# Whole ViT-tower kernel in raw Bass: patch embedding, linearised diffuser over a reference Gram matrix, packed FFN attention, top-2 MoE, with hand-placed semaphores and a reused input buffer

A Trainium2 kernel in raw Bass, reviewed for correctness before it was run.

## The reference

~~~python
import numpy as np
import jax
import jax.numpy as jnp
def _softmax(x, axis=-1):
    return jax.nn.softmax(x, axis=axis)
def _gelu(x):
    return jax.nn.gelu(x, approximate=True)
def _silu(x):
    return jax.nn.silu(x)
def _sigmoid(x):
    return jax.nn.sigmoid(x)
def _layernorm(x, axis=-1, eps=1e-05):
    m = jnp.mean(x, axis=axis, keepdims=True)
    v = jnp.var(x, axis=axis, keepdims=True)
    return (x - m) / jnp.sqrt(v + eps)
def _scatter_add(tgt, idx, src, axis=0):
    return tgt.at[idx].add(src)
def _segment_sum(src, seg, n):
    return jax.ops.segment_sum(src, seg, n)
kernel_name = 'mk_vit_tower_postln_d1_tok_img768_r4_80e2cc'
def setup_inputs(seed: int=0):
    np.random.seed(seed)
    _w = jnp.asarray
    def _rec_inputs():
        import jax
        import jax.numpy as jnp
        _rk = jax.random.key(seed)
        x = -0.000222058 + 0.999998 * jax.random.normal(jax.random.fold_in(_rk, 1), (32, 3, 96, 96), jnp.float32)
        return x
    x = _rec_inputs()
    def _L0_tok_setup():
        import jax, jax.numpy as jnp
        import numpy as np
        KERNEL = 16
        C = 3
        H = 128
        B = 32
        IN_FEAT = C * KERNEL * KERNEL
        HIDDEN = 192
        key = jax.random.key(seed)
        k1, k2, k3 = jax.random.split(key, 3)
        x = jax.random.normal(k1, (B, C, H, H), dtype=jnp.float32)
        bound = float(np.sqrt(6.0 / IN_FEAT))
        W = jax.random.uniform(k2, (HIDDEN, IN_FEAT), dtype=jnp.float32, minval=-bound, maxval=bound)
        b = jnp.zeros((HIDDEN,), dtype=jnp.float32)
        return {'x': x, 'W': W, 'b': b}
    _L0_tok_all = _L0_tok_setup()
    _L0_tok_in = {k: v for k, v in _L0_tok_all.items() if k in ('W', 'b')}
    del _L0_tok_all
    def _L0_attn_setup():
        import jax, jax.numpy as jnp
        import numpy as np
        NB_REF = 10
        HEADS = 12
        STEPS = 3
        TAU = 0.5
        LN_EPS = 1e-05
        COS_EPS = 1e-08
        def _encoder(z, fc1_w, fc1_b, fc2_w, fc2_b):
            h = jax.nn.gelu(z @ fc1_w + fc1_b, approximate=False)
            return h @ fc2_w + fc2_b
        def _layernorm(z, g, b):
            mu = jnp.mean(z, axis=-1, keepdims=True)
            var = jnp.mean(jnp.square(z - mu), axis=-1, keepdims=True)
            return (z - mu) * jax.lax.rsqrt(var + LN_EPS) * g + b
        def _projector_mask(x, ref, fc1_w, fc1_b, fc2_w, fc2_b):
            ex = _encoder(x, fc1_w, fc1_b, fc2_w, fc2_b)
            er = _encoder(ref, fc1_w, fc1_b, fc2_w, fc2_b)
            nx = jnp.maximum(jnp.linalg.norm(ex, axis=-1), COS_EPS)
            nr = jnp.maximum(jnp.linalg.norm(er, axis=-1), COS_EPS)
            cos = jnp.einsum('bne,rne->bnr', ex, er) / (nx[:, :, None] * nr.T[None])
            c = (jnp.mean(cos, axis=2) + 1.0) / 2.0
            return (0.5 + 0.5 * jnp.tanh(25.0 * (c - TAU)))[:, :, None]
        def _diffuser(x, ref, qv_w, k_w, proj_w, proj_b, ln_g, ln_b):
            B, N, C = x.shape
            hd = C // HEADS
            scale = hd ** (-0.5)
            k = (ref @ k_w).reshape(NB_REF, N, HEADS, hd).transpose(0, 2, 1, 3)
            for _ in range(STEPS):
                qv = (x @ qv_w).reshape(B, N, 2, HEADS, hd).transpose(2, 0, 3, 1, 4)
                q, v = (qv[0], qv[1])
                attn = jnp.einsum('bhnd,rhmd->brhnm', q, k) * scale
                attn = jnp.einsum('brhnm,brhkm->brhnk', attn, attn)
                o = jnp.einsum('brhnk,bhkd->brhnd', attn, v)
                o = o.reshape(B, NB_REF, N, C)
                x = jnp.mean(o.transpose(0, 2, 3, 1), axis=-1)
                x = _layernorm(x @ proj_w + proj_b, ln_g, ln_b)
            return x
        key = jax.random.key(seed)
        ks = jax.random.split(key, 11)
        D, B, N = (192, 8, 197)
        s = 0.02
        return {'x': jax.random.normal(ks[0], (B + NB_REF, N, D), jnp.float32), 'qv_w': jax.random.normal(ks[1], (D, 2 * D), jnp.float32) * s, 'k_w': jax.random.normal(ks[2], (D, D), jnp.float32) * s, 'proj_w': jax.random.normal(ks[3], (D, D), jnp.float32) * s, 'proj_b': jnp.zeros((D,), jnp.float32), 'ln_g': jnp.ones((D,), jnp.float32), 'ln_b': jnp.zeros((D,), jnp.float32), 'fc1_w': jax.random.normal(ks[4], (D, D // 4), jnp.float32) * s, 'fc1_b': jnp.zeros((D // 4,), jnp.float32), 'fc2_w': jax.random.normal(ks[5], (D // 4, D // 8), jnp.float32) * s, 'fc2_b': jnp.zeros((D // 8,), jnp.float32)}
    _L0_attn_all = _L0_attn_setup()
    _L0_attn_in = {k: v for k, v in _L0_attn_all.items() if k in ('qv_w', 'k_w', 'proj_w', 'proj_b', 'ln_g', 'ln_b', 'fc1_w', 'fc1_b', 'fc2_w', 'fc2_b')}
    del _L0_attn_all
    def _L0_ffn_setup():
        import jax, jax.numpy as jnp
        import numpy as np
        DIM = 192
        HEADS = 12
        EXPERTS = 8
        HID = 768
        TOP_K = 2
        LN_EPS = 1e-05
        def _layer_norm(x, g, b):
            mu = x.mean(-1, keepdims=True)
            var = ((x - mu) ** 2).mean(-1, keepdims=True)
            return (x - mu) * jax.lax.rsqrt(var + LN_EPS) * g + b
        def _attention(x, qkv_w, qkv_b, proj_w, proj_b):
            B, N, C = x.shape
            hd = C // HEADS
            qkv = (x @ qkv_w + qkv_b).reshape(B, N, 3, HEADS, hd).transpose(2, 0, 3, 1, 4)
            q, k, v = (qkv[0], qkv[1], qkv[2])
            attn = jax.nn.softmax(jnp.einsum('bhnd,bhmd->bhnm', q, k) * hd ** (-0.5), axis=-1)
            o = jnp.einsum('bhnm,bhmd->bhnd', attn, v).transpose(0, 2, 1, 3).reshape(B, N, C)
            return o @ proj_w + proj_b
        def _moe_mlp(xn, gate_w, w1, b1, w2, b2):
            T = xn.shape[0]
            logits = xn @ gate_w
            top_logits, top_idx = jax.lax.top_k(logits, TOP_K)
            top_gates = jax.nn.softmax(top_logits, axis=-1)
            gates = jnp.zeros((T, EXPERTS), xn.dtype).at[jnp.arange(T)[:, None], top_idx].set(top_gates)
            h = jax.nn.gelu(jnp.einsum('td,edh->teh', xn, w1) + b1, approximate=False)
            y = jnp.einsum('teh,ehd->ted', h, w2) + b2
            return jnp.einsum('ted,te->td', y, gates)
        key = jax.random.key(seed)
        ks = jax.random.split(key, 16)
        s = 0.02
        return {'x': jax.random.normal(ks[0], (8, 196, DIM), jnp.float32), 'ln1_g': jnp.ones((DIM,), jnp.float32), 'ln1_b': jnp.zeros((DIM,), jnp.float32), 'qkv_w': jax.random.normal(ks[1], (DIM, 3 * DIM), jnp.float32) * s, 'qkv_b': jnp.zeros((3 * DIM,), jnp.float32), 'proj_w': jax.random.normal(ks[2], (DIM, DIM), jnp.float32) * s, 'proj_b': jnp.zeros((DIM,), jnp.float32), 'ln2_g': jnp.ones((DIM,), jnp.float32), 'ln2_b': jnp.zeros((DIM,), jnp.float32), 'gate_w': jax.random.normal(ks[3], (DIM, EXPERTS), jnp.float32) * s, 'w1': jax.random.normal(ks[4], (EXPERTS, DIM, HID), jnp.float32) * s, 'b1': jnp.zeros((EXPERTS, HID), jnp.float32), 'w2': jax.random.normal(ks[5], (EXPERTS, HID, DIM), jnp.float32) * s, 'b2': jnp.zeros((EXPERTS, DIM), jnp.float32)}
    _L0_ffn_all = _L0_ffn_setup()
    _L0_ffn_in = {k: v for k, v in _L0_ffn_all.items() if k in ('ln1_g', 'ln1_b', 'qkv_w', 'qkv_b', 'proj_w', 'proj_b', 'ln2_g', 'ln2_b', 'gate_w', 'w1', 'b1', 'w2', 'b2')}
    del _L0_ffn_all
    return {'x': x, 'L0_tok_W': _L0_tok_in['W'], 'L0_tok_b': _L0_tok_in['b'], 'L0_attn_qv_w': _L0_attn_in['qv_w'], 'L0_attn_k_w': _L0_attn_in['k_w'], 'L0_attn_proj_w': _L0_attn_in['proj_w'], 'L0_attn_proj_b': _L0_attn_in['proj_b'], 'L0_attn_ln_g': _L0_attn_in['ln_g'], 'L0_attn_ln_b': _L0_attn_in['ln_b'], 'L0_attn_fc1_w': _L0_attn_in['fc1_w'], 'L0_attn_fc1_b': _L0_attn_in['fc1_b'], 'L0_attn_fc2_w': _L0_attn_in['fc2_w'], 'L0_attn_fc2_b': _L0_attn_in['fc2_b'], 'L0_ffn_ln1_g': _L0_ffn_in['ln1_g'], 'L0_ffn_ln1_b': _L0_ffn_in['ln1_b'], 'L0_ffn_qkv_w': _L0_ffn_in['qkv_w'], 'L0_ffn_qkv_b': _L0_ffn_in['qkv_b'], 'L0_ffn_proj_w': _L0_ffn_in['proj_w'], 'L0_ffn_proj_b': _L0_ffn_in['proj_b'], 'L0_ffn_ln2_g': _L0_ffn_in['ln2_g'], 'L0_ffn_ln2_b': _L0_ffn_in['ln2_b'], 'L0_ffn_gate_w': _L0_ffn_in['gate_w'], 'L0_ffn_w1': _L0_ffn_in['w1'], 'L0_ffn_b1': _L0_ffn_in['b1'], 'L0_ffn_w2': _L0_ffn_in['w2'], 'L0_ffn_b2': _L0_ffn_in['b2']}
def reference(x, L0_tok_W, L0_tok_b, L0_attn_qv_w, L0_attn_k_w, L0_attn_proj_w, L0_attn_proj_b, L0_attn_ln_g, L0_attn_ln_b, L0_attn_fc1_w, L0_attn_fc1_b, L0_attn_fc2_w, L0_attn_fc2_b, L0_ffn_ln1_g, L0_ffn_ln1_b, L0_ffn_qkv_w, L0_ffn_qkv_b, L0_ffn_proj_w, L0_ffn_proj_b, L0_ffn_ln2_g, L0_ffn_ln2_b, L0_ffn_gate_w, L0_ffn_w1, L0_ffn_b1, L0_ffn_w2, L0_ffn_b2):
    import jax
    import jax.numpy as jnp
    def _L0_tok_ref(x, W, b):
        import jax, jax.numpy as jnp
        import numpy as np
        KERNEL = 16
        C = 3
        H = 128
        B = 32
        IN_FEAT = C * KERNEL * KERNEL
        HIDDEN = 192
        bsz, c, h, w = x.shape
        step = h // KERNEL
        p = x.reshape(bsz, c, step, KERNEL, step, KERNEL)
        p = p.transpose(0, 2, 4, 1, 3, 5)
        p = p.reshape(bsz, step * step, c * KERNEL * KERNEL)
        return jnp.einsum('blf,hf->blh', p, W) + b
    def _L0_attn_ref(x, qv_w, k_w, proj_w, proj_b, ln_g, ln_b, fc1_w, fc1_b, fc2_w, fc2_b):
        import jax, jax.numpy as jnp
        import numpy as np
        NB_REF = 10
        HEADS = 12
        STEPS = 3
        TAU = 0.5
        LN_EPS = 1e-05
        COS_EPS = 1e-08
        def _encoder(z, fc1_w, fc1_b, fc2_w, fc2_b):
            h = jax.nn.gelu(z @ fc1_w + fc1_b, approximate=False)
            return h @ fc2_w + fc2_b
        def _layernorm(z, g, b):
            mu = jnp.mean(z, axis=-1, keepdims=True)
            var = jnp.mean(jnp.square(z - mu), axis=-1, keepdims=True)
            return (z - mu) * jax.lax.rsqrt(var + LN_EPS) * g + b
        def _projector_mask(x, ref, fc1_w, fc1_b, fc2_w, fc2_b):
            ex = _encoder(x, fc1_w, fc1_b, fc2_w, fc2_b)
            er = _encoder(ref, fc1_w, fc1_b, fc2_w, fc2_b)
            nx = jnp.maximum(jnp.linalg.norm(ex, axis=-1), COS_EPS)
            nr = jnp.maximum(jnp.linalg.norm(er, axis=-1), COS_EPS)
            cos = jnp.einsum('bne,rne->bnr', ex, er) / (nx[:, :, None] * nr.T[None])
            c = (jnp.mean(cos, axis=2) + 1.0) / 2.0
            return (0.5 + 0.5 * jnp.tanh(25.0 * (c - TAU)))[:, :, None]
        def _diffuser(x, ref, qv_w, k_w, proj_w, proj_b, ln_g, ln_b):
            B, N, C = x.shape
            hd = C // HEADS
            scale = hd ** (-0.5)
            k = (ref @ k_w).reshape(NB_REF, N, HEADS, hd).transpose(0, 2, 1, 3)
            for _ in range(STEPS):
                qv = (x @ qv_w).reshape(B, N, 2, HEADS, hd).transpose(2, 0, 3, 1, 4)
                q, v = (qv[0], qv[1])
                attn = jnp.einsum('bhnd,rhmd->brhnm', q, k) * scale
                attn = jnp.einsum('brhnm,brhkm->brhnk', attn, attn)
                o = jnp.einsum('brhnk,bhkd->brhnd', attn, v)
                o = o.reshape(B, NB_REF, N, C)
                x = jnp.mean(o.transpose(0, 2, 3, 1), axis=-1)
                x = _layernorm(x @ proj_w + proj_b, ln_g, ln_b)
            return x
        xm, ref = (x[:-NB_REF], jax.lax.stop_gradient(x[-NB_REF:]))
        correct_m = _projector_mask(xm, ref, fc1_w, fc1_b, fc2_w, fc2_b)
        corrected = _diffuser(xm * correct_m, ref, qv_w, k_w, proj_w, proj_b, ln_g, ln_b)
        out = correct_m * corrected + (1.0 - correct_m) * xm
        return jnp.concatenate((out, ref), axis=0)
    def _L0_ffn_ref(x, ln1_g, ln1_b, qkv_w, qkv_b, proj_w, proj_b, ln2_g, ln2_b, gate_w, w1, b1, w2, b2):
        import jax, jax.numpy as jnp
        import numpy as np
        DIM = 192
        HEADS = 12
        EXPERTS = 8
        HID = 768
        TOP_K = 2
        LN_EPS = 1e-05
        def _layer_norm(x, g, b):
            mu = x.mean(-1, keepdims=True)
            var = ((x - mu) ** 2).mean(-1, keepdims=True)
            return (x - mu) * jax.lax.rsqrt(var + LN_EPS) * g + b
        def _attention(x, qkv_w, qkv_b, proj_w, proj_b):
            B, N, C = x.shape
            hd = C // HEADS
            qkv = (x @ qkv_w + qkv_b).reshape(B, N, 3, HEADS, hd).transpose(2, 0, 3, 1, 4)
            q, k, v = (qkv[0], qkv[1], qkv[2])
            attn = jax.nn.softmax(jnp.einsum('bhnd,bhmd->bhnm', q, k) * hd ** (-0.5), axis=-1)
            o = jnp.einsum('bhnm,bhmd->bhnd', attn, v).transpose(0, 2, 1, 3).reshape(B, N, C)
            return o @ proj_w + proj_b
        def _moe_mlp(xn, gate_w, w1, b1, w2, b2):
            T = xn.shape[0]
            logits = xn @ gate_w
            top_logits, top_idx = jax.lax.top_k(logits, TOP_K)
            top_gates = jax.nn.softmax(top_logits, axis=-1)
            gates = jnp.zeros((T, EXPERTS), xn.dtype).at[jnp.arange(T)[:, None], top_idx].set(top_gates)
            h = jax.nn.gelu(jnp.einsum('td,edh->teh', xn, w1) + b1, approximate=False)
            y = jnp.einsum('teh,ehd->ted', h, w2) + b2
            return jnp.einsum('ted,te->td', y, gates)
        B, N, C = x.shape
        x = x + _attention(_layer_norm(x, ln1_g, ln1_b), qkv_w, qkv_b, proj_w, proj_b)
        xn = _layer_norm(x, ln2_g, ln2_b).reshape(B * N, C)
        moe_out = _moe_mlp(xn, gate_w, w1, b1, w2, b2).reshape(B, N, C)
        return x + moe_out
    h = _L0_tok_ref(x, L0_tok_W, L0_tok_b)
    h = _layernorm(h + _L0_attn_ref(h, L0_attn_qv_w, L0_attn_k_w, L0_attn_proj_w, L0_attn_proj_b, L0_attn_ln_g, L0_attn_ln_b, L0_attn_fc1_w, L0_attn_fc1_b, L0_attn_fc2_w, L0_attn_fc2_b), axis=-1)
    h = _layernorm(h + _L0_ffn_ref(h, L0_ffn_ln1_g, L0_ffn_ln1_b, L0_ffn_qkv_w, L0_ffn_qkv_b, L0_ffn_proj_w, L0_ffn_proj_b, L0_ffn_ln2_g, L0_ffn_ln2_b, L0_ffn_gate_w, L0_ffn_w1, L0_ffn_b1, L0_ffn_w2, L0_ffn_b2), axis=-1)
    return h
_drawn_inputs = setup_inputs
def setup_inputs(seed=0):
    import zlib
    import numpy as np
    out = dict(_drawn_inputs(seed))
    spreads = {'L0_tok_b': (0.0, 0.1),
     'L0_attn_proj_b': (0.0, 0.1),
     'L0_attn_ln_g': (1.0, 0.2),
     'L0_attn_ln_b': (0.0, 0.1),
     'L0_attn_fc1_b': (0.0, 0.1),
     'L0_attn_fc2_b': (0.0, 0.1),
     'L0_ffn_ln1_g': (1.0, 0.6),
     'L0_ffn_ln1_b': (0.0, 0.8),
     'L0_ffn_qkv_b': (0.0, 0.456),
     'L0_ffn_proj_b': (0.0, 0.1),
     'L0_ffn_ln2_g': (1.0, 0.6),
     'L0_ffn_ln2_b': (0.0, 0.59),
     'L0_ffn_b1': (0.0, 0.73),
     'L0_ffn_b2': (0.0, 0.271)}
    factors = {'L0_ffn_qkv_w': 4.27, 'L0_ffn_proj_w': 2.823}
    for name, (base, spread) in spreads.items():
        noise = np.random.default_rng([zlib.crc32(name.encode()), seed]).standard_normal(out[name].shape)
        drawn = base * np.exp(spread * noise) if base else spread * noise
        out[name] = jnp.asarray(drawn.astype(out[name].dtype))
    for name, factor in factors.items():
        out[name] = (out[name] * factor).astype(out[name].dtype)
    return out
~~~

## The kernel

A first version; none has passed the check yet.

The kernel computes the full forward pass on one core in fp32, with tokens packed three images (108 rows) to a tile and eleven tiles in all. The diffuser's attention product is rewritten as q·G·(qᵀv) per head, where G is a block-diagonal Gram matrix of the reference keys folded into the query weight. The head-major reshape of the reference goes through a DRAM scratch. FFN attention pads each head to 32 rows, so that four row groups run side by side and extra rows carry the cross-image mask. The MoE runs densely over eight experts, with gates applied during PSUM evacuation, and the consumed `xT` buffer is reused for later intermediates.

~~~python
from contextlib import ExitStack
import concourse.bass as bass
from concourse import mybir
ALU = mybir.AluOpType
ACT = mybir.ActivationFunctionType
F32 = mybir.dt.float32
AX_X = mybir.AxisListType.X
B, N, C = 32, 36, 192
NREF = 10
BM = B - NREF
HEADS, HD = 12, 16
JB = 3
T = JB * N
NT = -(-B // JB)
NTOK = NT * T
MT = -(-BM // JB)
KF = 6
HF = C // 2
E1, E2 = C // 4, C // 8
STEPS = 3
EXP, HID = 8, 768
HJ = HID // 128
EPS = 1e-5
COS_EPS = 1e-8
FIRST_REF = BM * N - (MT - 1) * T
LAST = B * N - (NT - 1) * T
CHUNKS = [(0, 4), (4, 4), (8, 3)]
(V_TOKB, V_APB, V_ALG, V_ALB, V_L1G, V_L1B, V_FPB, V_L2G, V_L2B, V_VB) = range(10)
def vit_kernel(nc, d, out):
    with ExitStack() as ctx:
        def sb(name, shape, dt=F32):
            return ctx.enter_context(nc.sbuf_tensor(name, shape, dt))
        def sem(name):
            return ctx.enter_context(nc.semaphore(name))
        bank = [ctx.enter_context(nc.psum_tensor(f"bank{i}", [128, 512], F32)) for i in range(8)]
        xT = sb("xT", [128, NT, KF, T])
        tokw = sb("tokw", [128, KF, C])
        vecs = sb("vecs", [T, 10, C])
        fc1 = sb("fc1", [HF, 2, E1])
        fc1b = sb("fc1b", [E1, 1])
        fc2 = sb("fc2", [E1, E2])
        fc2b = sb("fc2b", [T, E2])
        kw = sb("kw", [HF, 2, C])
        wqv = sb("wqv", [HF, 2, 2 * C])
        wq = sb("wq", [HF, 2, C])
        wqT = sb("wqT", [HF, 2, C])
        wpa = sb("wpa", [HF, 2, C])
        wqkp = sb("wqkp", [HF, 2, 2, 384])
        wv2 = sb("wv2", [HF, 2, C])
        wpf = sb("wpf", [HF, 2, C])
        qkbm = sb("qkbm", [128, 2, 3, T])
        gate = sb("gate", [HF, 2, EXP])
        w1 = sb("w1", [HF, EXP, 2, HID])
        w2 = sb("w2", [128, EXP, HJ, C])
        b1 = sb("b1", [128, EXP, HJ])
        b2 = sb("b2", [EXP, C])
        ident = sb("ident", [T, T])
        sel = sb("sel", [T, 2, T])
        colm = sb("colm", [HF, JB, T])
        rowm = sb("rowm", [T, 4])
        bdm = sb("bdm", [HF, 2, HF])
        iota8 = sb("iota8", [T, 2, EXP])
        h = sb("h", [T, NT, C])
        hT = sb("hT", [HF, 2, NTOK])
        e1T = sb("e1T", [E1, NTOK])
        ex = sb("ex", [T, NT, E2])
        exs = sb("exs", [T, NT, E2])
        nrm = sb("nrm", [T, NT])
        rb = sb("rb", [T, E2])
        cosm = sb("cosm", [T, MT])
        th = sb("th", [T, MT])
        mask = sb("mask", [T, MT])
        omask = sb("omask", [T, MT])
        kref = sb("kref", [T, 4, C])
        gbd = sb("gbd", [HF, 2, HF])
        epsc = sb("epsc", [128, 1])
        xs = sb("xs", [T, NT, C])
        xTs = sb("xTs", [HF, 2, 2, T])
        spare = xT[:].rearrange("p t k n -> p (t k n)")
        qp = spare[0:T, 0:384].rearrange("p (b c) -> p b c", b=2)
        vm = spare[0:T, 384:1536].rearrange("p (b f j c) -> p b f j c", b=2, f=2, j=JB)
        qTm = spare[0:HF, 1536:2832].rearrange("p (b f j c) -> p b f j c", b=2, f=2, j=JB)
        osb = spare[0:T, 2832:3600].rearrange("p (b c) -> p b c", b=4)
        oc = spare[0:T, 3600:4368].rearrange("p (b c) -> p b c", b=4)
        rm = sb("rm", [HF, 2, JB, HF])
        ocT = sb("ocT", [HF, 2, T])
        ln_in = sb("ln_in", [T, C])
        stats = sb("stats", [T, 6])
        mv = sb("mv", [T, 2])
        std = sb("std", [T, 1])
        rstd = sb("rstd", [T, 1])
        lnt = sb("lnt", [T, C])
        h1 = xs
        x1 = sb("x1", [T, 2, C])
        x1T = sb("x1T", [HF, 2, T])
        qkT = sb("qkT", [128, 2, 3, T])
        v2 = sb("v2", [T, C])
        s_max = sb("s_max", [T, HEADS])
        prob = spare[0:T, 0:HEADS * T].rearrange("p (u m) -> p u m", u=HEADS)
        psm = sb("psm", [T, HEADS])
        prec = sb("prec", [T, HEADS])
        probT = spare[0:T, HEADS * T:2 * HEADS * T].rearrange("p (u m) -> p u m", u=HEADS)
        ao = sb("ao", [T, C])
        aoT = sb("aoT", [HF, 2, T])
        base = h
        xn = sb("xn", [T, 2, C])
        xnT = hT
        lg = sb("lg", [T, NT, EXP])
        m1 = sb("m1", [T, NT, EXP])
        m2 = sb("m2", [T, NT, EXP])
        lt = sb("lt", [T, NT, EXP])
        gts = sb("gts", [T, NT, EXP])
        vv = sb("vv", [T, 6, NT])
        gT = spare[0:EXP, 5500:5500 + NT * T].rearrange("p (t n) -> p t n", t=NT)
        hidT = spare[:, 0:2 * HJ * 4 * T].rearrange("p (b j n) -> p b j n", b=2, j=HJ)
        scratch = nc.dram_tensor("scratch", [MT, JB * HEADS * N * HD], F32, kind="Internal").ap()
        x_in = [sem(f"x_in{t}") for t in range(NT)]
        early_in = sem("early_in")
        attn_in = sem("attn_in")
        ffn_in = sem("ffn_in")
        exp_in = [sem(f"exp_in{e}") for e in range(EXP)]
        oc_loaded = [sem(f"oc_loaded{i}") for i in range(4)]
        S = {}
        for name in ("eps_ready tok_psum h_ready hT_psum hT_ready e1_psum e1_ready ex_psum sq_ready nrm_ready "
                     "exn_ready rb_psum cos_ready th_ready mask_ready k_psum k_ready g_psum g_ready wqg_psum wqg_ready "
                     "xs_ready xT_psum xT_ready qT_psum qv_psum qp_ready vm_ready qTm_ready r_psum rm_ready o_psum "
                     "o_ready o_stored ocT_psum ocT_ready y_psum y_read var_ready std_ready "
                     "x1_ready x1T_psum x1T_ready qk_psum qk_ready v_psum v_ready s_psum s_shifted p_exp p_ready "
                     "pT_psum pT_ready ao_psum ao_ready aoT_psum aoT_ready pr_psum xn_ready xnT_psum xnT_ready "
                     "lg_psum gex_in gex_ready gts_ready gT_psum gT_ready b2_psum b2_read hid_psum hid_ready ye_psum ye_read "
                     "out_ready out_stored dve_chain").split():
            S[name] = sem(name)
        block = ctx.enter_context(nc.Block())
        NI = STEPS * MT
        EARLY = ["tokw", "vecs", "fc1", "fc1b", "fc2", "fc2b", "ident", "sel", "rowm", "kw", "wqT", "bdm"]
        DIFF = ["wq", "wqv", "colm", "wpa"]
        FFN = ["wqkp", "wv2", "wpf", "qkbm", "gate", "b1", "b2", "iota8"]
        tiles = dict(tokw=tokw, vecs=vecs, fc1=fc1, fc1b=fc1b, fc2=fc2, fc2b=fc2b, ident=ident, sel=sel, rowm=rowm,
                     kw=kw, wqT=wqT, bdm=bdm, wq=wq, wqv=wqv, colm=colm, wpa=wpa, wqkp=wqkp, wv2=wv2, wpf=wpf,
                     qkbm=qkbm, gate=gate, b1=b1, b2=b2, iota8=iota8)
        @block.sync
        def _(sp):
            sp.dma_start(tokw[:], d["tokw"]).then_inc(early_in, 16)
            for t in range(2):
                sp.dma_start(xT[:, t], d["xT"][t]).then_inc(x_in[t], 16)
            for name in EARLY[1:]:
                sp.dma_start(tiles[name][:], d[name]).then_inc(early_in, 16)
            for t in range(2, NT):
                sp.dma_start(xT[:, t], d["xT"][t]).then_inc(x_in[t], 16)
            for name in DIFF:
                sp.dma_start(tiles[name][:], d[name]).then_inc(attn_in, 16)
            for name in FFN:
                sp.dma_start(tiles[name][:], d[name]).then_inc(ffn_in, 16)
            for e in range(EXP):
                sp.dma_start(w1[:, e], d["w1"][e]).then_inc(exp_in[e], 16)
                sp.dma_start(w2[:, e], d["w2"][e]).then_inc(exp_in[e], 16)
            for i in range(NI):
                t = i % MT
                sp.wait_ge(S["o_ready"], i + 1)
                for j in range(JB):
                    sp.dma_start(scratch[t].rearrange("(j h n d) -> j n h d", j=JB, h=HEADS, n=N)[j],
                                 osb[j * N:(j + 1) * N, i % 4].rearrange("p (h d) -> p h d", h=HEADS)
                                 ).then_inc(S["o_stored"], 16)
                sp.wait_ge(S["o_stored"], 16 * JB * (i + 1))
                if i >= 4:
                    sp.wait_ge(S["ocT_psum"], i - 3)
                sp.dma_start(oc[:, i % 4], scratch[t].rearrange("(p c) -> p c", p=T)).then_inc(oc_loaded[i % 4], 16)
            out_tiles = out.rearrange("b n c -> (b n) c")
            for t in range(NT):
                rows = T if t < NT - 1 else LAST
                sp.wait_ge(S["out_ready"], t + 1)
                sp.dma_start(out_tiles[t * T:t * T + rows], h1[0:rows, t]).then_inc(S["out_stored"], 16)
            sp.wait_ge(S["out_stored"], 16 * NT)
        @block.tensor
        def _(pe):
            def mm(o, l, r, start=True, stop=True):
                return nc.tensor.matmul(o, l, r, start=start, stop=stop)
            def turn(o, i):
                for f in range(2):
                    last = nc.tensor.transpose(o[:, f, :], i[:, f * HF:(f + 1) * HF], ident[:])
                return last
            def halves(b):
                return bank[b][0:HF, 0:2 * T].rearrange("p (f t) -> p f t", f=2)
            pe.wait_ge(early_in, 16 * len(EARLY))
            for t in range(NT + 1):
                if t < NT:
                    pe.wait_ge(x_in[t], 16)
                    if t >= 2:
                        pe.wait_ge(S["h_ready"], t - 1)
                    for k in range(KF):
                        last = mm(bank[t % 2][0:T, 0:C], xT[:, t, k, :], tokw[:, k, :], k == 0, k == KF - 1)
                    last.then_inc(S["tok_psum"], 1)
                if t >= 1:
                    pe.wait_ge(S["h_ready"], t)
                    if t >= 3:
                        pe.wait_ge(S["hT_ready"], t - 2)
                    turn(halves(2 + (t - 1) % 2), h[:, t - 1]).then_inc(S["hT_psum"], 1)
            for c, (t0, n) in enumerate(CHUNKS):
                pe.wait_ge(S["hT_ready"], t0 + n)
                for k in range(2):
                    last = mm(bank[4 + c][0:E1, 0:n * T], fc1[:, k, :], hT[:, k, t0 * T:(t0 + n) * T], k == 0, k == 1)
                last.then_inc(S["e1_psum"], 1)
            for i in range(4):
                t = MT - 1 + i
                for k in range(2):
                    last = mm(bank[i][0:T, 0:C], hT[:, k, t * T:(t + 1) * T], kw[:, k, :], k == 0, k == 1)
                last.then_inc(S["k_psum"], 1)
            pe.wait_ge(S["e1_ready"], len(CHUNKS))
            for t in range(NT):
                last = mm(bank[7][0:T, t * E2:(t + 1) * E2], e1T[:, t * T:(t + 1) * T], fc2[:])
            last.then_inc(S["ex_psum"], 1)
            pe.wait_ge(S["k_ready"], 4)
            for f in range(2):
                for i in range(4):
                    rows = T if i < 3 else LAST
                    a = kref[0:rows, i, f * HF:(f + 1) * HF]
                    last = mm(bank[2][0:HF, f * HF:(f + 1) * HF], a, a, i == 0, i == 3)
            last.then_inc(S["g_psum"], 1)
            pe.wait_ge(S["g_ready"], 1)
            for k in range(2):
                for f in range(2):
                    last = mm(bank[3][0:HF, k * C + f * HF:k * C + (f + 1) * HF],
                              wqT[:, f, k * HF:(k + 1) * HF], gbd[:, f, :])
            last.then_inc(S["wqg_psum"], 1)
            pe.wait_ge(S["exn_ready"], 1)
            for i in range(4):
                rows = T if i < 3 else LAST
                last = mm(bank[6][0:T, 0:E2], sel[0:rows, int(i > 0), :], ex[0:rows, MT - 1 + i, :], i == 0, i == 3)
            last.then_inc(S["rb_psum"], 1)
            pe.wait_ge(attn_in, 16 * len(DIFF))
            pe.wait_ge(S["wqg_ready"], 1)
            for i in range(NI + 5):
                if i < NI:
                    pe.wait_ge(S["xs_ready"], i + 1)
                    if i >= 1:
                        pe.wait_ge(S["xT_ready"], i)
                    turn(halves(0), xs[:, i % MT]).then_inc(S["xT_psum"], 1)
                if 1 <= i <= NI:
                    q = i - 1
                    pe.wait_ge(S["qp_ready"], q + 1)
                    pe.wait_ge(S["vm_ready"], q + 1)
                    if q >= 1:
                        pe.wait_ge(S["rm_ready"], q)
                    for f in range(2):
                        last = mm(bank[3 + f][0:HF, 0:JB * HF], qp[:, q % 2, f * HF:(f + 1) * HF], vm[:, q % 2, f].rearrange("p j c -> p (j c)"))
                    last.then_inc(S["r_psum"], 1)
                if i < NI:
                    pe.wait_ge(S["xT_ready"], i + 1)
                    if i >= 1:
                        pe.wait_ge(S["qTm_ready"], i)
                        pe.wait_ge(S["vm_ready"], i)
                    for f in range(2):
                        for k in range(2):
                            last = mm(bank[1][0:HF, f * T:(f + 1) * T], wq[:, k, f * HF:(f + 1) * HF], xTs[:, i % 2, k, :], k == 0, k == 1)
                    last.then_inc(S["qT_psum"], 1)
                    for k in range(2):
                        last = mm(bank[2][0:T, 0:2 * C], xTs[:, i % 2, k, :], wqv[:, k, :], k == 0, k == 1)
                    last.then_inc(S["qv_psum"], 1)
                if 1 <= i <= NI:
                    q = i - 1
                    pe.wait_ge(S["rm_ready"], q + 1)
                    pe.wait_ge(S["qTm_ready"], q + 1)
                    if q >= 1:
                        pe.wait_ge(S["o_ready"], q)
                    for f in range(2):
                        for j in range(JB):
                            last = mm(bank[5][0:T, f * HF:(f + 1) * HF], qTm[:, q % 2, f, j, :], rm[:, f, j, :], j == 0, j == JB - 1)
                    last.then_inc(S["o_psum"], 1)
                if i >= 5:
                    q = i - 5
                    pe.wait_ge(oc_loaded[q % 4], 16 * (q // 4 + 1))
                    turn(halves(6), oc[:, q % 4]).then_inc(S["ocT_psum"], 1)
                    pe.wait_ge(S["ocT_ready"], q + 1)
                    if q >= 1:
                        pe.wait_ge(S["y_read"], q)
                    for k in range(2):
                        last = mm(bank[7][0:T, 0:C], ocT[:, k, :], wpa[:, k, :], k == 0, k == 1)
                    last.then_inc(S["y_psum"], 1)
            pe.wait_ge(ffn_in, 16 * len(FFN))
            def after_attention(t):
                pe.wait_ge(S["ao_ready"], t + 1)
                turn(halves(0), ao[:]).then_inc(S["aoT_psum"], 1)
                pe.wait_ge(S["aoT_ready"], t + 1)
                for k in range(2):
                    last = mm(bank[7][0:T, 0:C], aoT[:, k, :], wpf[:, k, :], k == 0, k == 1)
                last.then_inc(S["pr_psum"], 1)
                pe.wait_ge(S["xn_ready"], t + 1)
                turn(halves(0), xn[:, t % 2]).then_inc(S["xnT_psum"], 1)
                pe.wait_ge(S["xnT_ready"], t + 1)
            for t in range(NT):
                pe.wait_ge(S["x1_ready"], t + 1)
                turn(halves(0), x1[:, t % 2]).then_inc(S["x1T_psum"], 1)
                pe.wait_ge(S["x1T_ready"], t + 1)
                for a in range(2):
                    for g in range(3):
                        for k in range(2):
                            last = mm(bank[5 + a][:, g * T:(g + 1) * T], wqkp[:, k, a, g * 128:(g + 1) * 128], x1T[:, k, :], k == 0, k == 1)
                last.then_inc(S["qk_psum"], 1)
                for k in range(2):
                    last = mm(bank[7][0:T, 0:C], x1T[:, k, :], wv2[:, k, :], k == 0, k == 1)
                last.then_inc(S["v_psum"], 1)
                pe.wait_ge(S["qk_ready"], t + 1)
                for g in range(3):
                    for r in range(4):
                        rows = slice(32 * r, 32 * r + 32)
                        last = mm(bank[1 + r][0:T, g * T:(g + 1) * T], qkT[rows, 0, g, :], qkT[rows, 1, g, :])
                last.then_inc(S["s_psum"], 1)
                pe.wait_ge(S["p_exp"], t + 1)
                for r in range(4):
                    for g in range(3):
                        last = nc.tensor.transpose(bank[1 + r][0:T, g * T:(g + 1) * T], prob[:, 3 * r + g, :], ident[:])
                    last.then_inc(S["pT_psum"], 1)
                pe.wait_ge(S["pT_ready"], 4 * (t + 1))
                pe.wait_ge(S["v_ready"], t + 1)
                for hh in range(HEADS):
                    last = mm(bank[0][0:T, hh * HD:(hh + 1) * HD], probT[:, hh, :], v2[:, hh * HD:(hh + 1) * HD])
                last.then_inc(S["ao_psum"], 1)
                after_attention(t)
            for t in range(NT):
                for k in range(2):
                    last = mm(bank[0][0:T, t * EXP:(t + 1) * EXP], xnT[:, k, t * T:(t + 1) * T], gate[:, k, :], k == 0, k == 1)
            last.then_inc(S["lg_psum"], 1)
            pe.wait_ge(S["gts_ready"], 1)
            for t in range(NT):
                last = nc.tensor.transpose(bank[1 + t // 4][0:EXP, (t % 4) * T:(t % 4 + 1) * T], gts[:, t, :], ident[:])
            last.then_inc(S["gT_psum"], 1)
            pe.wait_ge(S["gT_ready"], 1)
            for t in range(NT):
                if t >= 2:
                    pe.wait_ge(S["b2_read"], t - 1)
                mm(bank[6 + t % 2][0:T, 0:C], gT[:, t, :], b2[:]).then_inc(S["b2_psum"], 1)
            def second(i):
                e, (t0, n) = i // 3, CHUNKS[i % 3]
                pe.wait_ge(S["hid_ready"], HJ * (i + 1))
                for u in range(n):
                    y = e * NT + t0 + u
                    if y < 2:
                        pe.wait_ge(S["b2_read"], NT)
                    else:
                        pe.wait_ge(S["ye_read"], y - 1)
                    for j in range(HJ):
                        last = mm(bank[6 + y % 2][0:T, 0:C], hidT[:, i % 2, j, u * T:(u + 1) * T], w2[:, e, j, :], j == 0, j == HJ - 1)
                    last.then_inc(S["ye_psum"], 1)
            for i in range(3 * EXP + 1):
                if i < 3 * EXP:
                    e, (t0, n) = i // 3, CHUNKS[i % 3]
                    if i % 3 == 0:
                        pe.wait_ge(exp_in[e], 32)
                    for j in range(HJ):
                        m = i * HJ + j
                        if m >= 4:
                            pe.wait_ge(S["hid_ready"], m - 3)
                        for k in range(2):
                            last = mm(bank[2 + m % 4][:, 0:n * T], w1[:, e, k, j * 128:(j + 1) * 128], xnT[:, k, t0 * T:(t0 + n) * T], k == 0, k == 1)
                        last.then_inc(S["hid_psum"], 1)
                if i >= 1:
                    second(i - 1)
        @block.scalar
        def _(act):
            def copy(o, i):
                return nc.scalar.activation(o, i, ACT.Copy)
            def halves(b):
                return bank[b][0:HF, 0:2 * T].rearrange("p (f t) -> p f t", f=2)
            act.wait_ge(S["eps_ready"], 1)
            for t in range(NT):
                act.wait_ge(S["hT_psum"], t + 1)
                copy(hT[:, :, t * T:(t + 1) * T], halves(2 + t % 2)).then_inc(S["hT_ready"], 1)
            for c, (t0, n) in enumerate(CHUNKS):
                act.wait_ge(S["e1_psum"], c + 1)
                nc.scalar.activation(e1T[:, t0 * T:(t0 + n) * T], bank[4 + c][0:E1, 0:n * T], ACT.Gelu, bias=fc1b[:, 0:1]).then_inc(S["e1_ready"], 1)
            for i in range(4):
                act.wait_ge(S["k_psum"], i + 1)
                src = bank[i][0:T, 0:C]
                if i == 0:
                    nc.scalar.activation(kref[:, i, :], src, ACT.Copy, scale=rowm[:, 3:4]).then_inc(S["k_ready"], 1)
                else:
                    copy(kref[:, i, :], src).then_inc(S["k_ready"], 1)
            act.wait_ge(S["sq_ready"], 1)
            nc.scalar.activation(nrm[:], nrm[:], ACT.Sqrt).then_inc(S["nrm_ready"], 1)
            act.wait_ge(S["cos_ready"], 1)
            nc.scalar.activation(th[:], cosm[:], ACT.Tanh, scale=12.5).then_inc(S["th_ready"], 1)
            def sqrt_var(n):
                act.wait_ge(S["var_ready"], n)
                nc.scalar.activation(std[:], mv[:, 1:2], ACT.Sqrt, bias=epsc[0:T, 0:1]).then_inc(S["std_ready"], 1)
            for i in range(NI + 5):
                if i < NI:
                    act.wait_ge(S["xT_psum"], i + 1)
                    if i >= 2:
                        act.wait_ge(S["qv_psum"], i - 1)
                    copy(xTs[:, i % 2], halves(0)).then_inc(S["xT_ready"], 1)
                    act.wait_ge(S["qv_psum"], i + 1)
                    if i >= 2:
                        act.wait_ge(S["r_psum"], i - 1)
                    copy(qp[:, i % 2], bank[2][0:T, 0:C]).then_inc(S["qp_ready"], 1)
                    for j in range(JB):
                        last = nc.scalar.activation(vm[:, i % 2, :, j, :], bank[2][0:T, C:2 * C].rearrange("p (f c) -> p f c", f=2), ACT.Copy, scale=rowm[:, j:j + 1])
                    last.then_inc(S["vm_ready"], 1)
                if 1 <= i <= NI:
                    q = i - 1
                    act.wait_ge(S["o_psum"], q + 1)
                    if q >= 4:
                        act.wait_ge(S["o_stored"], 16 * JB * (q - 3))
                    copy(osb[:, q % 4], bank[5][0:T, 0:C]).then_inc(S["o_ready"], 1)
                if i >= 5:
                    q = i - 5
                    act.wait_ge(S["ocT_psum"], q + 1)
                    if q >= 1:
                        act.wait_ge(S["y_psum"], q)
                    copy(ocT[:], halves(6)).then_inc(S["ocT_ready"], 1)
                    sqrt_var(q + 1)
            n_ln = NI
            for t in range(NT):
                sqrt_var(n_ln + 1)
                sqrt_var(n_ln + 2)
                n_ln += 2
                act.wait_ge(S["x1T_psum"], t + 1)
                copy(x1T[:], halves(0)).then_inc(S["x1T_ready"], 1)
                act.wait_ge(S["v_psum"], t + 1)
                copy(v2[:], bank[7][0:T, 0:C]).then_inc(S["v_ready"], 1)
                act.wait_ge(S["s_shifted"], t + 1)
                nc.scalar.activation(prob, prob, ACT.Exp, scale=float(HD) ** -0.5).then_inc(S["p_exp"], 1)
                for r in (1, 3):
                    act.wait_ge(S["pT_psum"], 4 * t + r + 1)
                    copy(probT[:, 3 * r:3 * r + 3, :].rearrange("p a b -> p (a b)"), bank[1 + r][0:T, 0:3 * T]).then_inc(S["pT_ready"], 1)
                act.wait_ge(S["aoT_psum"], t + 1)
                copy(aoT[:], halves(0)).then_inc(S["aoT_ready"], 1)
                sqrt_var(n_ln + 1)
                n_ln += 1
                act.wait_ge(S["xnT_psum"], t + 1)
                copy(xnT[:, :, t * T:(t + 1) * T], halves(0)).then_inc(S["xnT_ready"], 1)
            act.wait_ge(S["gex_in"], 1)
            nc.scalar.activation(vv[:, 3, :], vv[:, 2, :], ACT.Exp).then_inc(S["gex_ready"], 1)
            act.wait_ge(S["gT_psum"], 1)
            for c, (t0, n) in enumerate(CHUNKS):
                last = copy(gT[:, t0:t0 + n, :].rearrange("p a b -> p (a b)"), bank[1 + c][0:EXP, 0:n * T])
            last.then_inc(S["gT_ready"], 1)
            for i in range(3 * EXP):
                e, (t0, n) = i // 3, CHUNKS[i % 3]
                if i >= 2:
                    act.wait_ge(S["ye_psum"], ((i - 2) // 3) * NT + CHUNKS[(i - 2) % 3][0] + CHUNKS[(i - 2) % 3][1])
                for j in range(HJ):
                    m = i * HJ + j
                    act.wait_ge(S["hid_psum"], m + 1)
                    nc.scalar.activation(hidT[:, i % 2, j, 0:n * T], bank[2 + m % 4][:, 0:n * T], ACT.Gelu, bias=b1[:, e, j:j + 1]).then_inc(S["hid_ready"], 1)
            for t in range(NT):
                sqrt_var(n_ln + 1)
                n_ln += 1
        @block.vector
        def _(dve):
            V = nc.vector
            chain = [0]
            n_ln = [0]
            def link(ins):
                chain[0] += 1
                ins.then_inc(S["dve_chain"], 1)
                dve.wait_ge(S["dve_chain"], chain[0])
            def vec(v):
                return vecs[:, v, :]
            def layernorm(o, x, gain=None, shift=None):
                link(V.bn_stats(stats[:], x))
                n_ln[0] += 1
                V.bn_aggr(mv[:], stats[:]).then_inc(S["var_ready"], 1)
                dve.wait_ge(S["var_ready"], n_ln[0])
                dve.wait_ge(S["std_ready"], n_ln[0])
                link(V.reciprocal(rstd[:], std[:]))
                if gain is None:
                    return V.tensor_scalar(o, x, mv[:, 0:1], rstd[:, 0:1], ALU.subtract, ALU.mult)
                link(V.tensor_scalar(lnt[:], x, mv[:, 0:1], rstd[:, 0:1], ALU.subtract, ALU.mult))
                link(V.tensor_tensor(lnt[:], lnt[:], vec(gain), ALU.mult))
                return V.tensor_tensor(o, lnt[:], vec(shift), ALU.add)
            V.memset(epsc[:], EPS).then_inc(S["eps_ready"], 1)
            dve.wait_ge(early_in, 16 * len(EARLY))
            for t in range(NT):
                dve.wait_ge(S["tok_psum"], t + 1)
                V.tensor_tensor(h[:, t], bank[t % 2][0:T, 0:C], vec(V_TOKB), ALU.add).then_inc(S["h_ready"], 1)
            dve.wait_ge(S["ex_psum"], 1)
            link(V.tensor_tensor(ex[:], bank[7][0:T, 0:NT * E2].rearrange("p (t e) -> p t e", t=NT),
                                 fc2b[:, None, :].broadcast_to([T, NT, E2]), ALU.add))
            link(V.tensor_tensor(exs[:], ex[:], ex[:], ALU.mult))
            V.tensor_reduce(nrm[:], exs[:], AX_X, ALU.add).then_inc(S["sq_ready"], 1)
            dve.wait_ge(S["g_psum"], 1)
            V.tensor_tensor(gbd[:], bank[2][0:HF, 0:C].rearrange("p (f c) -> p f c", f=2),
                            bdm[:, 1:2, :].broadcast_to([HF, 2, HF]), ALU.mult).then_inc(S["g_ready"], 1)
            dve.wait_ge(S["wqg_psum"], 1)
            dve.wait_ge(attn_in, 16 * len(DIFF))
            V.tensor_copy(wqv[:, :, 0:C], bank[3][0:HF, 0:2 * C].rearrange("p (k c) -> p k c", k=2)).then_inc(S["wqg_ready"], 1)
            dve.wait_ge(S["nrm_ready"], 1)
            link(V.tensor_scalar(nrm[:], nrm[:], COS_EPS, None, ALU.max))
            link(V.reciprocal(nrm[:], nrm[:]))
            V.tensor_tensor(ex[:], ex[:], nrm[:, :, None].broadcast_to([T, NT, E2]), ALU.mult).then_inc(S["exn_ready"], 1)
            dve.wait_ge(S["rb_psum"], 1)
            dve.wait_ge(S["exn_ready"], 1)
            link(V.tensor_copy(rb[:], bank[6][0:T, 0:E2]))
            link(V.tensor_tensor(exs[:, 0:MT], ex[:, 0:MT], rb[:, None, :].broadcast_to([T, MT, E2]), ALU.mult))
            V.tensor_reduce(cosm[:], exs[:, 0:MT], AX_X, ALU.add).then_inc(S["cos_ready"], 1)
            dve.wait_ge(S["th_ready"], 1)
            link(V.tensor_scalar(mask[:], th[:], 0.5, 0.5, ALU.mult, ALU.add))
            link(V.tensor_scalar(omask[:], mask[:], -1.0, 1.0, ALU.mult, ALU.add))
            for t in range(MT):
                V.tensor_scalar(xs[:, t], h[:, t], mask[:, t:t + 1], None, ALU.mult).then_inc(S["xs_ready"], 1)
            for i in range(NI + 5):
                if i < NI:
                    dve.wait_ge(S["qT_psum"], i + 1)
                    if i >= 2:
                        dve.wait_ge(S["o_psum"], i - 1)
                    for f in range(2):
                        last = V.tensor_tensor(qTm[:, i % 2, f], bank[1][0:HF, f * T:(f + 1) * T][:, None, :].broadcast_to([HF, JB, T]), colm[:], ALU.mult)
                    last.then_inc(S["qTm_ready"], 1)
                if 1 <= i <= NI:
                    q = i - 1
                    dve.wait_ge(S["r_psum"], q + 1)
                    if q >= 1:
                        dve.wait_ge(S["o_psum"], q)
                    for f in range(2):
                        last = V.tensor_tensor(rm[:, f], bank[3 + f][0:HF, 0:JB * HF].rearrange("p (j c) -> p j c", j=JB),
                                               bdm[:, 0:1, :].broadcast_to([HF, JB, HF]), ALU.mult)
                    last.then_inc(S["rm_ready"], 1)
                if i >= 5:
                    q = i - 5
                    dve.wait_ge(S["y_psum"], q + 1)
                    V.tensor_tensor(ln_in[:], bank[7][0:T, 0:C], vec(V_APB), ALU.add).then_inc(S["y_read"], 1)
                    dve.wait_ge(S["y_read"], q + 1)
                    if q < NI - MT:
                        dve.wait_ge(S["xT_psum"], q + 1)
                    layernorm(xs[:, q % MT], ln_in[:], V_ALG, V_ALB).then_inc(S["xs_ready"], 1)
            dve.wait_ge(S["xs_ready"], MT + NI)
            dve.wait_ge(ffn_in, 16 * len(FFN))
            for t in range(NT):
                if t < MT:
                    link(V.tensor_scalar(ln_in[:], xs[:, t], mask[:, t:t + 1], None, ALU.mult))
                    link(V.scalar_tensor_tensor(out=ln_in[:], in0=h[:, t], scalar=omask[:, t:t + 1], in1=ln_in[:], op0=ALU.mult, op1=ALU.add))
                    link(V.tensor_tensor(ln_in[:], ln_in[:], h[:, t], ALU.add))
                if t >= MT:
                    link(V.tensor_scalar(ln_in[:], h[:, t], 2.0, None, ALU.mult))
                if t == MT - 1:
                    link(V.tensor_tensor(lnt[:], h[:, t], h[:, t], ALU.add))
                    link(V.tensor_scalar(lnt[:], lnt[:], rowm[:, 3:4], None, ALU.mult))
                    link(V.scalar_tensor_tensor(out=ln_in[:], in0=ln_in[:], scalar=rowm[:, 0:1], in1=lnt[:], op0=ALU.mult, op1=ALU.add))
                link(layernorm(h1[:, t], ln_in[:]))
                if t >= 2:
                    dve.wait_ge(S["x1T_psum"], t - 1)
                layernorm(x1[:, t % 2], h1[:, t], V_L1G, V_L1B).then_inc(S["x1_ready"], 1)
                dve.wait_ge(S["x1_ready"], t + 1)
                dve.wait_ge(S["qk_psum"], t + 1)
                for a in range(2):
                    last = V.tensor_tensor(qkT[:, a].rearrange("p g t -> p (g t)"), bank[5 + a][:, 0:3 * T], qkbm[:, a].rearrange("p g t -> p (g t)"), ALU.add)
                last.then_inc(S["qk_ready"], 1)
                dve.wait_ge(S["s_psum"], t + 1)
                for r in range(4):
                    last = V.tensor_reduce(s_max[:, 3 * r:3 * r + 3], bank[1 + r][0:T, 0:3 * T].rearrange("p (u m) -> p u m", u=3), AX_X, ALU.max)
                link(last)
                for r in range(4):
                    last = V.tensor_tensor(prob[:, 3 * r:3 * r + 3, :], bank[1 + r][0:T, 0:3 * T].rearrange("p (u m) -> p u m", u=3),
                                           s_max[:, 3 * r:3 * r + 3, None].broadcast_to([T, 3, T]), ALU.subtract)
                last.then_inc(S["s_shifted"], 1)
                dve.wait_ge(S["p_exp"], t + 1)
                link(V.tensor_reduce(psm[:], prob, AX_X, ALU.add))
                link(V.reciprocal(prec[:], psm[:]))
                for r in (0, 2):
                    dve.wait_ge(S["pT_psum"], 4 * t + r + 1)
                    V.tensor_copy(probT[:, 3 * r:3 * r + 3, :].rearrange("p a b -> p (a b)"), bank[1 + r][0:T, 0:3 * T]).then_inc(S["pT_ready"], 1)
                dve.wait_ge(S["ao_psum"], t + 1)
                link(V.tensor_tensor(ao[:].rearrange("p (u m) -> p u m", u=HEADS), bank[0][0:T, 0:C].rearrange("p (u m) -> p u m", u=HEADS),
                                     prec[:, :, None].broadcast_to([T, HEADS, HD]), ALU.mult))
                V.tensor_tensor(ao[:], ao[:], vec(V_VB), ALU.add).then_inc(S["ao_ready"], 1)
                dve.wait_ge(S["pr_psum"], t + 1)
                link(V.tensor_tensor(ln_in[:], bank[7][0:T, 0:C], vec(V_FPB), ALU.add))
                link(V.tensor_tensor(ln_in[:], ln_in[:], h1[:, t], ALU.add))
                V.tensor_tensor(base[:, t], ln_in[:], h1[:, t], ALU.add)
                if t >= 2:
                    dve.wait_ge(S["xnT_psum"], t - 1)
                layernorm(xn[:, t % 2], ln_in[:], V_L2G, V_L2B).then_inc(S["xn_ready"], 1)
                dve.wait_ge(S["xn_ready"], t + 1)
            dve.wait_ge(S["lg_psum"], 1)
            link(V.tensor_copy(lg[:], bank[0][0:T, 0:NT * EXP].rearrange("p (t e) -> p t e", t=NT)))
            def wide(v):
                return v[:, :, None].broadcast_to([T, NT, EXP])
            def rows8(k):
                return iota8[:, k:k + 1, :].broadcast_to([T, NT, EXP])
            for n, m in ((0, m1), (1, m2)):
                link(V.tensor_reduce(vv[:, n, :], lg[:], AX_X, ALU.max))
                link(V.tensor_tensor(m[:], lg[:], wide(vv[:, n, :]), ALU.is_equal))
                link(V.tensor_tensor(lt[:], m[:], rows8(1), ALU.mult))
                link(V.tensor_reduce(vv[:, 4, :], lt[:], AX_X, ALU.min))
                link(V.tensor_tensor(m[:], rows8(1), wide(vv[:, 4, :]), ALU.is_equal))
                if n == 0:
                    link(V.tensor_scalar(lt[:], m[:], -3.0e38, None, ALU.mult))
                    link(V.scalar_tensor_tensor(out=lg[:], in0=lt[:], scalar=0.0, in1=lg[:], op0=ALU.add, op1=ALU.add))
            V.tensor_tensor(vv[:, 2, :], vv[:, 1, :], vv[:, 0, :], ALU.subtract).then_inc(S["gex_in"], 1)
            dve.wait_ge(S["gex_ready"], 1)
            link(V.tensor_scalar(vv[:, 4, :], vv[:, 3, :], 1.0, None, ALU.add))
            link(V.reciprocal(vv[:, 4, :], vv[:, 4, :]))
            link(V.tensor_tensor(vv[:, 5, :], vv[:, 3, :], vv[:, 4, :], ALU.mult))
            link(V.tensor_tensor(m1[:], m1[:], wide(vv[:, 4, :]), ALU.mult))
            link(V.tensor_tensor(m2[:], m2[:], wide(vv[:, 5, :]), ALU.mult))
            V.tensor_tensor(gts[:], m1[:], m2[:], ALU.add).then_inc(S["gts_ready"], 1)
            dve.wait_ge(S["gts_ready"], 1)
            for t in range(NT):
                dve.wait_ge(S["b2_psum"], t + 1)
                V.tensor_tensor(base[:, t], bank[6 + t % 2][0:T, 0:C], base[:, t], ALU.add).then_inc(S["b2_read"], 1)
            dve.wait_ge(S["b2_read"], NT)
            for y in range(EXP * NT):
                e, t = y // NT, y % NT
                dve.wait_ge(S["ye_psum"], y + 1)
                if e:
                    dve.wait_ge(S["ye_read"], y - NT + 1)
                V.scalar_tensor_tensor(out=base[:, t], in0=bank[6 + y % 2][0:T, 0:C], scalar=gts[:, t, e:e + 1], in1=base[:, t],
                                       op0=ALU.mult, op1=ALU.add).then_inc(S["ye_read"], 1)
            dve.wait_ge(S["ye_read"], EXP * NT)
            for t in range(NT):
                layernorm(h1[:, t], base[:, t]).then_inc(S["out_ready"], 1)
                dve.wait_ge(S["out_ready"], t + 1)
def kernel(**inputs):
    import numpy as np
    import concourse.bacc as bacc
    from concourse.bass_utils import run_bass_kernel_spmd
    a = {k.replace("L0_", ""): np.asarray(v) for k, v in inputs.items()}
    def halves(w):
        return w.reshape(2, HF, -1).transpose(1, 0, 2)
    x = np.zeros((NT * JB, N, KF * 128), np.float32)
    x[:B] = a["x"].reshape(B, 3, 6, 16, 6, 16).transpose(0, 2, 4, 1, 3, 5).reshape(B, N, -1)
    image = np.arange(T) // N
    place = np.arange(T) % N
    head = np.arange(HF) // HD
    same = (place[:, None] == place[None, :]) * np.float32(1.0 / NREF)
    sel = np.stack([same * (np.arange(T) >= FIRST_REF)[:, None], same], 1)
    qkv_w, qkv_b = a["ffn_qkv_w"], a["ffn_qkv_b"]
    wqkp = np.zeros((C, 2, HEADS, 32), np.float32)
    order = np.arange(HEADS).reshape(4, 3).T.reshape(-1)
    wqkp[:, :, :, :HD] = qkv_w[:, :2 * C].reshape(C, 2, HEADS, HD)[:, :, order]
    qkbm = np.zeros((2, 3, 4, 32, T), np.float32)
    qkbm[:, :, :, :HD] = qkv_b[:2 * C].reshape(2, HEADS, HD)[:, order].reshape(2, 3, 4, HD)[..., None]
    for j in range(JB):
        qkbm[0, :, :, HD + j] = image != j
        qkbm[1, :, :, HD + j] = np.where(image == j, np.float32(-2.0 ** 100), np.float32(0))
    vec = [a["tok_b"], a["attn_proj_b"], a["attn_ln_g"], a["attn_ln_b"], a["ffn_ln1_g"], a["ffn_ln1_b"],
           a["ffn_proj_b"], a["ffn_ln2_g"], a["ffn_ln2_b"], qkv_b[2 * C:]]
    e = np.arange(EXP)
    data = {
        "xT": x.reshape(NT, T, KF, 128).transpose(0, 3, 2, 1),
        "tokw": a["tok_W"].reshape(C, KF, 128).transpose(2, 1, 0),
        "vecs": np.broadcast_to(np.stack(vec)[None], (T, 10, C)),
        "fc1": halves(a["attn_fc1_w"]), "fc1b": a["attn_fc1_b"][:, None], "fc2": a["attn_fc2_w"],
        "fc2b": np.broadcast_to(a["attn_fc2_b"][None], (T, E2)),
        "kw": halves(a["attn_k_w"]), "wqv": halves(a["attn_qv_w"]),
        "wq": halves(a["attn_qv_w"][:, :C]), "wqT": halves(a["attn_qv_w"][:, :C].T),
        "wpa": halves(a["attn_proj_w"]),
        "wqkp": halves(wqkp.reshape(C, -1)).reshape(HF, 2, 2, 384), "wv2": halves(qkv_w[:, 2 * C:]),
        "wpf": halves(a["ffn_proj_w"]),
        "qkbm": qkbm.reshape(2, 3, 128, T).transpose(2, 0, 1, 3),
        "gate": halves(a["ffn_gate_w"]),
        "w1": a["ffn_w1"].reshape(EXP, 2, HF, HID).transpose(0, 2, 1, 3),
        "w2": a["ffn_w2"].reshape(EXP, HJ, 128, C).transpose(0, 2, 1, 3),
        "b1": a["ffn_b1"].reshape(EXP, HJ, 128).transpose(2, 0, 1), "b2": a["ffn_b2"],
        "ident": np.eye(T), "sel": sel,
        "colm": np.broadcast_to((image[None] == np.arange(JB)[:, None])[None], (HF, JB, T)),
        "rowm": np.stack([image == 0, image == 1, image == 2, np.arange(T) >= FIRST_REF], 1),
        "bdm": np.stack([(head[:, None] == head[None]) * 1.0, (head[:, None] == head[None]) / (HD * NREF)], 1),
        "iota8": np.broadcast_to(np.stack([e, e - EXP])[None], (T, 2, EXP)),
    }
    nc = bacc.Bacc("TRN2", target_bir_lowering=False, num_devices=1)
    arrays, aps = {}, {}
    for name, v in data.items():
        v = np.ascontiguousarray(v, dtype=np.float32)
        arrays["in_" + name] = v
        aps[name] = nc.dram_tensor("in_" + name, v.shape, F32, kind="ExternalInput").ap()
    out = nc.dram_tensor("out", (B, N, C), F32, kind="ExternalOutput").ap()
    vit_kernel(nc, aps, out)
    r = run_bass_kernel_spmd(nc, [arrays], core_ids=[0])
    return r.results[0]["out"]
~~~

## The check

The check is the build for the chip, then a run in the instruction-level simulator with its race detector on. The run must end, and the outputs must be finite and agree with the reference within bounds. The ways it can end:

A. it passes
B. a data race: two accesses to the same memory (SBUF, PSUM or DRAM) that nothing orders, a PSUM bank conflict among them
C. a semaphore race: a wait that different increments can meet, or an increment or clear that is not ordered with a wait and can change what the wait sees
D. deadlock or hang: instructions wait on each other for ever, whether the build finds the cycle, the simulator stops, or the run times out
E. NaN or inf turns up in an output or on the way
F. wrong values: finite, but they differ from the reference by more than the check allows
G. a read of memory that was never written or still holds another tile's data, or an access out of bounds
H. the build refuses the kernel: no space, an operand or instruction that the hardware rules do not allow, or a check of the builder such as low-precision accumulation
I. the chip stops the program with an error

## The review, before the run

**Space.** Summing every `sb(...)` gives 51,957 fp32 words, or 207,828 bytes per partition. The Trainium skill's page on SBUF leaves about 208 KiB (212,992 bytes) on trn2, so it fits with about 5 KB spare. PSUM is exactly eight banks. About 100 semaphores are used.

**The `spare` alias of `xT`.** `qp`, `vm`, `qTm`, `osb` and `oc` occupy words 0–4368 without overlap. Each first write follows `qv_psum`, `qT_psum` or `o_ready`, all after PE's last token matmul and every `x_in` wait. `prob`/`probT` (0–2592) are first written after `s_psum`, when the diffuser is finished. `hidT` ends at 5184 and `gT` spans 5500–6688, inside 7128. Safe.

**Diffuser loop (24 trips plus 5).**
- Bank 0 is guarded by `xT_ready`, bank 1 by `qTm_ready`, and bank 2 by `vm_ready`.
- Banks 3/4 are guarded by `rm_ready`, bank 5 by `o_ready`, bank 6 by `ocT_ready`, and bank 7 by `y_read`.
- The double buffers hold: `xTs` waits `qv_psum >= i-1`, `qp`/`vm` wait `r_psum >= i-1`, and `qTm` waits `o_psum >= i-1`.
- `osb` has four slots and waits `16 * JB * (q - 3)`, which covers store q-4.
- Trip i needs the LN of i-8, issued in loop index i-3, so there is no cycle.
- `xs_ready` ends at 8+24, which is what DVE waits for.

**DMA semaphores.** The three stores of a trip share `o_stored`, but SP waits for all 48 before going on, so partial counts never mix. `oc_loaded` is one per slot, and reuse waits `ocT_psum >= i-3`. Scratch slot t is rewritten eight trips later, after LN of the older trip. `early_in`, `attn_in`, `ffn_in` and `exp_in` are awaited only at their totals (192, 64, 128, 32).

**FFN attention.** `pT_ready` is incremented by two engines, but PE waits for 4(t+1), which needs all four. ACT reads banks 2 and 4 while DVE reads 1 and 3. Bank 7 goes from v to the projection only after `v_ready`. Bank 0's four uses per tile are separated by `x1T_ready`, `ao_ready`, `aoT_ready` and `xnT_ready`.

**MoE.** Hidden banks 2–5 wait `hid_ready >= m-3`. `hidT` reuse waits for the last tile of chunk i-2. Output banks 6/7 wait `ye_read >= y-1`. Accumulation into `base[:, t]` waits `ye_read >= y-NT+1`.

**Same-engine hazards.** DVE read-after-write goes through `link` or a wait on its own semaphore. `mv` and `std` are protected by `var_ready`/`std_ready`; ACT and DVE count layer norms in the same order. One `lnt` reuse between diffuser norms rests on in-order completion, since the following linked `bn_stats` is awaited first.

**Layout and maths.** FIRST_REF is 36 and LAST is 72. The Gram matrix covers 72+108+108+72 = 360 reference rows, scaled by 1/(16·10). The `(j h n d)` store and `(p c)` load reproduce the untransposed reshape. `order` places head 3r+g at group g, row block r, matching `prob[:, 3*r+g]`. The tanh scale of 12.5 is right.

**PSUM flags.** Groups within one bank run one after another, so no `start` clears a partial sum still in use. The four row groups of the score matmul write four different banks, as the Trainium skill's page on PSUM requires.

**Numerics.** Masked scores are −2^100, and the row's own image supplies the maximum, so the exponential gives 0. The second top-k pass uses −3e38, still finite. Padded rows carry the token bias and stay finite. A near-tie between second and third expert could flip a token; the expected gap is far above fp32 error.

**Least trusted place.** `qkT[rows, 0, g, :]` starts at partition 96 for r=3 with no explicit tile position. The Trainium skill's TensorE page lists 96 as legal, but the builder must derive it. The tight SBUF total comes next.

Chances: A 62%, B 9%, C 3%, D 3%, E 2%, F 7%, G 2%, H 11%, I 1%.

Forecast: A.

## The result

The version passed the check.

## Why

The version built, ran to the end and agreed with the reference. No earlier try and no run with a part left out is shown, so the reasons below come from reading the code.

**The folded query weight.** DMA fills all of `wqv`, then DVE replaces its first `C` columns with the product from bank 3. `dve.wait_ge(attn_in, 16 * len(DIFF))` comes before that copy, so all four loads, 64 increments, have landed. Without it the load could race with the copy and put the plain weight back (not run).

**The reused input buffer.** `spare` is a view of `xT`. PE waits `x_in[t]` for every tile and finishes the token matmuls before it issues the diffuser matmul behind `qv_psum`, which ACT awaits before writing `qp`. The views live in one phase are disjoint: `qp` to `oc` end at word 4368, `hidT` at 5184, and `gT` starts at 5500. Starting `gT` below 5184 would have let hidden activations land on it. The first of them waits `hid_psum`, which a matmul issued after the bias matmuls raises, so keeping the two apart would then have rested on PE's own sequence (not run).

**The DRAM round trip.** Each trip adds 3 x 16 = 48 to `o_stored`, and SP waits `16 * JB * (i + 1)` before it loads `oc`, so no load can pass on part of a trip's stores. Loads use one semaphore per slot, and `sp.wait_ge(S["ocT_psum"], i - 3)` holds slot i % 4 until trip i-4 has been transposed. A single semaphore for all four slots would have allowed increments of two loads in flight to meet one wait (not run).

**The pipeline distance.** For i >= 8, trip i needs the norm of trip i-8, which DVE issues at loop index i-8+5 = i-3. PE issues that trip's projection at the same index. The holder therefore comes before the waiter in code order on every engine, so the loop closes without a cycle. With `MT` at 5 the norm would fall in the index that waits for it, after PE's wait, and PE would hang (not run).

**Shared semaphore `pT_ready`.** ACT adds two per tile and DVE adds two. PE waits `4 * (t + 1)`, which only all four copies can meet. A wait for fewer could have been met by more than one set of copies (not run).

**Row-packed scores.** `order` puts head 3r+g in group g, row block r. The four blocks write banks 1 to 4, one bank per row group. Rows 16 to 18 of each block carry the image mask, and -2^100 times the scale still gives an exponential of 0. The build accepted the block that starts at partition 96.

**PSUM groups.** Every accumulation opens with `start` and ends before the next one in its bank begins, so no clear falls inside an open sum.

**Space.** The tiles sum to 207,828 bytes per partition, and the build accepted them.

**What stays open.** The run does not show how close any value came to its bound, nor how near a top-2 choice came to flipping. Nor does it separate ordering by semaphore from ordering by an engine's own sequence. In `link(last)` after the four `s_max` reductions, and in the many `last.then_inc(...)` lines, one increment stands for several instructions. The detector accepted these, but no variant was run.

## On a chip

The pass does not show that the chip's tables for `Sqrt`, `Gelu`, `Tanh` and `Exp` give the simulator's values, or that a near-tie in the top-2 choice falls the same way; nothing shown settles either. By the code, several DVE and ACT results share one increment on the last instruction, so a chip run also leans on each engine completing its instructions in order.

## The review in hindsight

The forecast was right. The deciding steps were the counted ones: the norm of trip i-8 being issued at index i-3, the 48 increments per trip on `o_stored`, the word ranges inside `spare`, and the SBUF sum. Each closed a doubt with a number. The partition-96 operand, named as least trusted, was accepted by the build.

One statement is looser than the code. The review says "DVE read-after-write goes through `link` or a wait on its own semaphore" and names one `lnt` reuse as resting on in-order completion. The four `s_max` reductions have only the last one linked, so three of them also rest on it, as do the grouped `last.then_inc` producers. Its statement that the first writes to the aliased views follow "`qv_psum`, `qT_psum` or `o_ready`" holds: the load into `oc` waits `o_ready`, and the first write to `osb` waits `o_psum`, which itself comes after `qv_psum`.

The review does not mention the `attn_in` wait in front of the `wqv` overwrite as a separate risk, though a DMA and DVE write the same columns there. None of this changed the outcome.

## What to carry to other kernels

In a hand-synchronised kernel, write down for each software-pipelined loop the index at which the needed value is issued and the index at which it is awaited, and check that the first precedes the second on every engine. When several DMAs or engines raise one semaphore, check for each wait that no other mix of the increments that can be in flight meets it; one semaphore per slot in flight is a way to keep them apart. Where a buffer is loaded by DMA and then partly overwritten by an engine, find the wait on the load in front of the overwrite. When a consumed buffer is given new views, list their word ranges by phase and name the semaphore that ends the old use.
